# Macaron transformer block: routed feed-forward, ALiBi rotary attention, routed feed-forward

A Trainium2 kernel in Tile, and a series of changes to it. Each change is traced through the code, then its result is given.

The kernel runs a routed expert feed-forward over four token blocks, then attention over eight sequences in four head groups each, then a second routed feed-forward. Rows go to the experts by indirect DMAs issued from the Pool engine, and each 128-row tile loads its expert's weights by a register offset. From the attention until the overflow tiles of the second feed-forward, operations are first noted in a `Plan`, which records for each one its engine, cost, `due`, `needs` and the tiles it touches. `order()` simulates the engines, and `room` counts slots per tag, so that a tile is placed only when the tile it replaces has no unplaced user. The result is issued under `manual_schedule` for PE, DVE, ACT and SP, Pool instructions are chained by `behind`, and Tile adds the semaphores.

## The inputs

The reference program's inputs, by name, type and shape:

~~~text
L0_attn_x: float32 [8, 256, 128]
L0_attn_qkv_w: float32 [384, 128]
L0_attn_proj_w: float32 [128, 128]
L0_attn_proj_b: float32 [128]
L0_attn_slopes: float32 [16]
L0_ffn_router_w: float32 [128, 8]
L0_ffn_w1: float32 [8, 128, 352]
L0_ffn_v1: float32 [8, 128, 352]
L0_ffn_w2: float32 [8, 352, 128]
L0_ffn_bias: float32 [128]
~~~

## The kernel

This version passes the check below. Parts that the changes do not touch are left out, as marked.

~~~python
from contextlib import ExitStack, nullcontext
import concourse.bass as bass
import concourse.tile as tile
from concourse import mybir
from concourse.masks import make_identity
from concourse._compat import with_exitstack
F32 = mybir.dt.float32
I32 = mybir.dt.int32
U32 = mybir.dt.uint32
AF = mybir.ActivationFunctionType
ALU = mybir.AluOpType
AX = mybir.AxisListType
P = 128
D = 128
E = 8
F = 352
NB, SEQ = 8, 256
NBLK = 4
TT = 4
TB = TT * P
H, HD = 16, 8
LN_EPS = 1e-5
CUTS = (0, 112, 224)
WW = 2 * F + 3 * D
REG = NB * SEQ + P
NT = (2 * NB * SEQ + E * (P - 1)) // P
SPARE = NT - 2 * NB * SEQ // P
ROWS = E * REG + SPARE * P
RW = D + 2
TOK = NB * SEQ
LOADS = 10
MOST = NT - 3
def full_tiles(blocks):
    return (2 * TB * blocks - E * (P - 1)) // P
# ... lines 35 to 50 left out
):
# ... lines 52 to 54 left out
    const = ctx.enter_context(tc.tile_pool(name="const", bufs=1))
    res = ctx.enter_context(tc.tile_pool(name="res", bufs=1))
    work = ctx.enter_context(tc.tile_pool(name="work", bufs=2))
    PS = bass.MemoryType.PSUM
    ps_a = ctx.enter_context(tc.tile_pool(name="ps_a", bufs=4, space=PS))
    ps_b = ctx.enter_context(tc.tile_pool(name="ps_b", bufs=2, space=PS))
    ps_c = ctx.enter_context(tc.tile_pool(name="ps_c", bufs=1, space=PS))
    dram = ctx.enter_context(tc.tile_pool(name="dram", bufs=1, space=bass.MemoryType.DRAM))
    xs0 = []
    for b in range(NBLK):
        t = res.tile([P, TT, D], F32, tag=f"x0_{b}", name=f"x0_{b}")
# ... lines 66 to 69 left out
    rw = const.tile([P, E], F32, name="rw")
    nc.scalar.dma_start(rw, router_w)
    wall = const.tile([P, E, WW], F32, name="wall")
    hb = const.tile([P, D], F32, name="hb")
    pb = const.tile([P, D], F32, name="pb")
    sl = const.tile([P, H], F32, name="sl")
# ... lines 76 to 85 left out
    qkvT = const.tile([P, 3 * D], F32, name="qkvT")
    pwT = const.tile([P, D], F32, name="pwT")
    cs = const.tile([P, 2, 2, 2, HD], F32, name="cs")
# ... lines 89 to 94 left out
    blank = const.tile([P, SPARE + E, RW], F32, name="blank")
    ident = const.tile([P, P], F32, name="ident")
    make_identity(nc, ident)
    half = const.tile([P, TT], F32, name="half")
    nc.vector.memset(half, -0.5)
    before = const.tile([P, P], F32, name="before")
# ... lines 101 to 105 left out
    ones = const.tile([P, P], F32, name="ones")
    nc.gpsimd.memset(ones, 1.0)
    def counting(shape, pattern, name):
        cf = const.tile(shape, F32, name=name)
        ci = cf.bitcast(I32)
        nc.gpsimd.iota(ci, pattern=pattern, base=0, channel_multiplier=0)
        nc.vector.tensor_copy(cf, ci)
        return cf
# ... lines 114 to 117 left out
    for b in range(NBLK):
        t = const.tile([P, 2, TT, RW], F32, tag=f"rows{b}", name=f"rows{b}")
# ... lines 120 to 127 left out
    upto = const.tile([P, E, E], F32, name="upto")
# ... lines 129 to 133 left out
    mask = const.tile([P, 4], F32, name="mask")
    vpad = [const.tile([P, 2, H, 32], F32, tag=f"vp{i}", name=f"vp{i}") for i in range(3)]
    strip = 3 * P
    alibi = const.tile([P, H, strip], F32, name="alibi")
    def behind(ins, other):
        tc.add_manual_dep(
            ins if isinstance(ins, mybir.Instruction) else ins.ins, other,
            mybir.DependencyInfo(
                mybir.DependencyClass.NoSync, mybir.DependencyReason.DATA
            ),
            reason="in the order of the text",
        )
    def attention_constants(other):
        def late(ins):
            behind(ins, other)
# ... lines 149 to 153 left out
        for b in range(NBLK):
            late(keep(part0, b, xs0[b]))
            yield
        for t in vpad:
# ... lines 158 to 160 left out
        di = work.tile([P, 2 * SEQ], F32, tag="yg", name="di", bufs=4)[:, :strip].bitcast(I32)
# ... lines 162 to 165 left out
        df = work.tile([P, 2 * SEQ], F32, tag="yg", name="df", bufs=4)[:, :strip]
# ... lines 167 to 174 left out
    def run(gen):
        for _ in gen:
            pass
    ENG = mybir.EngineType
    PE, DVE, ACT, POOL, SP = ENG.PE, ENG.DVE, ENG.Activation, ENG.Pool, ENG.SP
    class Root:
        def __init__(self, make, slot=None, bufs=0, bank=False):
            self.make, self.slot, self.bufs, self.bank = make, slot, bufs, bank
            self.tile = None
            self.ops = []
        def real(self):
            if self.tile is None:
                self.tile = self.make()
            return self.tile
    class Late:
        def __init__(self, root, steps=(), region=None):
            self.root, self.steps, self.region = root, steps, region
        def __getitem__(self, idx):
            region = self.region
            if not self.steps:
                region = idx if isinstance(idx, tuple) else (idx,)
            return Late(self.root, self.steps + (("__getitem__", (idx,), {}),), region)
        def view(self, name, *a, **k):
            return Late(self.root, self.steps + ((name, a, k),), self.region)
        def rearrange(self, *a, **k):
            return self.view("rearrange", *a, **k)
        def unsqueeze(self, *a):
            return self.view("unsqueeze", *a)
        def to_broadcast(self, *a):
            return self.view("to_broadcast", *a)
        def bitcast(self, *a):
            return self.view("bitcast", *a)
        def real(self):
            t = self.root.real()
            for name, a, k in self.steps:
                t = getattr(t, name)(*a, **k)
            return t
    def real(x):
        return x.real() if isinstance(x, Late) else x
    def meet(a, b):
        if a is None or b is None:
            return True
        for i, j in zip(a, b):
            ends = []
            for x in (i, j):
                if isinstance(x, int):
                    ends.append((x, x + 1))
                else:
                    ends.append((x.start or 0, 1 << 30 if x.stop is None else x.stop))
            if ends[0][1] <= ends[1][0] or ends[1][1] <= ends[0][0]:
                return False
        return True
    class Op:
        def __init__(self, eng, us, due, lands):
            self.eng, self.us, self.due, self.lands = eng, us, due, lands
            self.calls, self.needs, self.roots = [], set(), []
            self.end = None
    class Plan:
        hop = 0.2
        def __init__(self):
            self.ops, self.one, self.due, self.needs = [], None, 0.0, []
            self.slots = {}
        def note(self, eng, us, call, reads, writes, lands=0.0):
            op = self.one
            if op is None or op.calls and op.eng is not eng:
                assert op is None
                op = Op(eng, us, self.due, lands)
                op.needs.update(self.needs)
                self.ops.append(op)
            elif not op.calls:
                op.eng = eng
            op.calls.append(call)
            for late, writing in [(x, False) for x in reads] + [(x, True) for x in writes]:
                root = late.root
                for other, region, wrote in root.ops:
                    if other is op:
                        continue
                    if root.bank and (other.eng is not eng or wrote != writing):
                        op.needs.add(other)
                    elif (wrote or writing) and meet(region, late.region):
                        op.needs.add(other)
                root.ops.append((op, late.region, writing))
                if root not in op.roots:
                    op.roots.append(root)
            return op
        def group(self, us):
            plan = self
            class Group:
                def __enter__(self):
                    plan.one = Op(None, us, plan.due, 0.0)
                    plan.one.needs.update(plan.needs)
                    plan.ops.append(plan.one)
                    return plan.one
                def __exit__(self, *_):
                    plan.one = None
            return Group()
        def room(self, op, t):
            wanted = {}
            for root in op.roots:
                if root.placed:
                    continue
                line = self.slots.setdefault(root.slot, [])
                k = len(line) + wanted.get(root.slot, 0) - root.bufs
                wanted[root.slot] = wanted.get(root.slot, 0) + 1
                if k >= len(line):
                    return None
                for o, _, _ in line[k].ops if k >= 0 else ():
                    if o.end is None:
                        return None
                    t = max(t, o.end + o.lands + (0.0 if o.eng is op.eng else self.hop))
            return t
        def order(self):
            unmet, then = {}, {op: [] for op in self.ops}
            ready = {e: {} for e in (PE, DVE, ACT, POOL, SP)}
            free = {e: 0.0 for e in ready}
            for op in self.ops:
                for root in op.roots:
                    root.placed = root.slot is None
                for o in op.needs:
                    then[o].append(op)
                unmet[op] = len(op.needs)
                if not op.needs:
                    ready[op.eng][op] = 0.0
            done = []
            while any(ready.values()):
                best = None
                for e, ops in ready.items():
                    can = []
                    for op, t in ops.items():
                        t = self.room(op, max(t, free[e]))
                        if t is not None:
                            can.append((t, op.due, len(can), op))
                    if can:
                        soon = min(can)[0] + 0.1
                        first = min((c for c in can if c[0] <= soon), key=lambda c: c[1:3])
                        if best is None or first[0] < best[0]:
                            best = first
                assert best is not None, "the plan is stuck"
                op = best[-1]
# ... lines 314 to 330 left out
        def issue(self):
            for op in self.order():
                for call in op.calls:
                    call()
    plan = None
    class Hand:
        def __init__(self, engine, eng, us):
            self.engine, self.eng, self.us = engine, eng, us
        def __getattr__(self, name):
            def call(*a, us=None, lands=0.0, **k):
                f = getattr(self.engine, name)
                if plan is None:
                    return f(*[real(x) for x in a], **{n: real(x) for n, x in k.items()})
                outs = [x for n, x in k.items() if n in ("out", "accum_out")]
                ins = [x for n, x in k.items() if n not in ("out", "accum_out")]
                (ins if "out" in k else outs).extend(a[:1])
                ins.extend(a[1:])
                return plan.note(
                    self.eng, us or self.us,
                    lambda: f(*[real(x) for x in a], **{n: real(x) for n, x in k.items()}),
                    [x for x in ins if isinstance(x, Late)],
                    [x for x in outs if isinstance(x, Late)], lands,
                )
            return call
        def do(self, us, call, reads=(), writes=(), lands=0.0):
            if plan is None:
                return call()
            return plan.note(self.eng, us, call, reads, writes, lands)
    te = Hand(nc.tensor, PE, 0.21)
    ve = Hand(nc.vector, DVE, 0.18)
    sc = Hand(nc.scalar, ACT, 0.3)
    gp = Hand(nc.gpsimd, POOL, 0.7)
    sy = Hand(nc.sync, SP, 0.5)
    def new(pool, shape, dtype, tag, name, bufs=None):
        def make():
            return pool.tile(shape, dtype, tag=tag, name=name, bufs=bufs)
        if plan is None:
            return make()
        return Late(Root(
            make, (pool.name, tag), bufs or pool.bufs, pool in (ps_a, ps_b, ps_c)
        ))
    def held(t):
        return t if isinstance(t, Late) else Late(Root(lambda: t))
    def together(us):
        return plan.group(us) if plan is not None else nullcontext()
    early = True
    def scratch(name):
        if early:
            return new(ps_a, [P, TB], F32, "A", name)
        return new(ps_c, [P, TB], F32, "C", name)
# ... lines 381 to 403 left out
    def ln_apply(xt, n, stats, xn, tag, eng):
        mv, rs = stats
        if eng is sc:
            nb = new(work, [P, TT], F32, "nb", f"nb_{tag}")
            ins = ve.scalar_tensor_tensor(nb, mv[:, :, 0], -1.0, rs, ALU.mult, ALU.mult)
            if plan is None:
                norms.append(ins.ins.name)
        for t in range(n):
            if eng is sc:
                sc.activation(
                    xn[:, t, :], xt[:, t, :], AF.Identity, bias=nb[:, t : t + 1],
                    scale=rs[:, t : t + 1], us=0.3,
                )
            else:
                eng.tensor_scalar(
                    xn[:, t, :], xt[:, t, :], mv[:, t, 0:1], rs[:, t : t + 1],
                    ALU.subtract, ALU.mult, us=0.8 if eng is gp else 0.18,
                )
    def ln_turn(xn, n, xnT, tag):
        pt = scratch(f"lnT_{tag}")[:, : n * P]
        with together(0.14 * n):
            for t in range(n):
                te.transpose(pt[:, t * P : (t + 1) * P], xn[:, t, :], ident)
        sc.copy(xnT, pt, us=0.17 + 0.1 * n)
    placed = set()
    def apart(ins, group):
        tc.declare_no_dep(ins.ins, group=group, reason="rows of their own")
        tc.add_to_no_dep_group(group, ins.ins)
        placed.add(ins.ins.name)
    class Part:
        def __init__(self, i):
            self.i = i
            self.xs = dram.tile([ROWS, RW], F32, tag=f"xs{i}", name=f"xs{i}")
            self.ys = dram.tile([2 * TOK + (SPARE + E) * P, D], F32, tag=f"ys{i}", name=f"ys{i}")
            self.next = regions
            self.taken = work.tile([P, E + 1], F32, tag="taken", name=f"taken{i}", bufs=1)
            nc.vector.memset(self.taken, 0.0)
            self.waves = 0
            self.table, self.over = {}, None
            self.xb, self.sums = {}, {}
            self.sent = []
    boths = []
    for i in range(2):
        t = const.tile([P, TT + 1, E], F32, tag=f"both{i}", name=f"both{i}")
        nc.vector.memset(t[:, TT], 0.0)
        boths.append(t)
    def no_rows(part):
        spare = part.xs[E * REG :, :].rearrange("(n p) d -> p n d", p=P)
        apart(nc.sync.dma_start(spare, blank[:, :SPARE, :]), f"xs{part.i}")
    def route(part, b, xnT, tag):
        pl = scratch(f"rl_{tag}")[:, : TT * E].rearrange("p (t e) -> p t e", e=E)
        with together(0.4):
            for t in range(TT):
                te.matmul(pl[:, t, :], xnT[:, t * P : (t + 1) * P], rw, start=True, stop=True)
        best = new(work, [P, TT, E], F32, "r_best", f"r_best_{tag}")
        whose = new(work, [P, TT, E], U32, "r_whose", f"r_whose_{tag}")
        with together(0.6):
            for t in range(TT):
                ve.max(best[:, t, :], pl[:, t, :])
        with together(0.6):
            for t in range(TT):
                ve.max_index(whose[:, t, :], best[:, t, :], pl[:, t, :])
# ... lines 466 to 477 left out
        ve.tensor_tensor(both[:, :TT], pick[:, 0], pick[:, 1], ALU.add)
        pp = scratch(f"rp_{tag}")[:, : (TT + 1) * E].rearrange("p (t e) -> p t e", e=E)
        with together(0.5):
            te.matmul(pp, before, both, start=True, stop=False)
            for t in range(TT):
                n = TT - t
                te.matmul(
                    pp[:, t + 1 :, :], ones, both[:, t : t + 1, :].to_broadcast([P, n, E]),
                    start=False, stop=(n == 1),
                )
        row = new(work, full, F32, "r_row", f"r_row_{tag}")
        ve.tensor_tensor(
            row, pp[:, :TT, :], part.next.unsqueeze(1).to_broadcast(full), ALU.add
        )
        after_b = new(work, [P, E], F32, "r_next", f"r_next_{tag}", 3)
        ve.tensor_tensor(after_b, pp[:, TT, :], part.next, ALU.add)
        part.next = after_b
        prod = new(work, pair, F32, "r_prod", f"r_prod_{tag}")
        at = new(work, [P, 2, TT], I32, "r_at", f"r_at_{tag}")
        ve.tensor_tensor(prod, pick, row.unsqueeze(1).to_broadcast(pair), ALU.mult)
        def total():
            with nc.allow_low_precision("whole numbers below 2**24"):
                nc.vector.tensor_reduce(real(at), real(prod), AX.X, ALU.add)
        ve.do(0.2, total, [prod], [at])
        sm = new(work, [P, TT], F32, "r_sm", f"r_sm_{tag}")
        ve.tensor_reduce(sm, ex, AX.X, ALU.add)
        ve.reciprocal(sm, sm)
        ve.scalar_tensor_tensor(
            rows[b][:, :, :, D + 1].rearrange("p k t -> p t k"), ex[:, :, 0:2], 0.5,
            sm.unsqueeze(2).to_broadcast([P, TT, 2]), ALU.mult, ALU.mult,
        )
        for t in range(TT):
            for k in range(2):
                def scatter(t=t, k=k):
                    apart(
                        nc.gpsimd.indirect_dma_start(
                            out=part.xs, in_=real(rows[b])[:, k, t, :], in_offset=None,
                            out_offset=bass.IndirectOffsetOnAxis(
                                ap=real(at)[:, k, t : t + 1], axis=0
                            ),
                        ),
                        f"xs{part.i}",
                    )
                op = gp.do(1.27, scatter, [rows[b], at], (), 2.4)
                if plan is not None:
                    part.sent.append(op)
                    plan.due += 0.2
    def ffn_prep(part, b, xt, stats, eng):
        i = part.i
        xnT = new(work, [P, TB], F32, "xnT", f"xnT{i}_{b}")
        xn = rows[b][:, 0, :, 0:D]
        ln_apply(xt, TT, stats, xn, f"f{i}_{b}", eng)
        if eng is sc:
            sc.copy(rows[b][:, 1, :, 0:D], xn, us=0.58)
        else:
            gp.tensor_copy(rows[b][:, 1, :, 0:D], xn, us=1.3)
        ln_turn(xn, TT, xnT, f"f{i}_{b}")
        route(part, b, xnT, f"f{i}_{b}")
    def keep(part, b, xt):
        if part.i == 0:
            xb = new(res, [P, TT, D], F32, f"xb_{b}", f"xb_{b}")
        else:
            xb = x1b[b]
        part.xb[b] = xb
        eng = gp if part.i else ve
        return eng.tensor_tensor(
            xb, xt, hb.unsqueeze(1).to_broadcast([P, TT, D]), ALU.add, us=1.3
        )
    def wave(part, n, last):
        i, w = part.i, part.waves
        part.waves += 1
        tag = f"{i}_{w}"
        def small(name, shape):
            return new(work, shape, F32, f"t_{name}", f"t_{name}{tag}", 1)
        if last:
            free = new(work, [P, E], I32, "t_free", f"t_free{i}", 1)
            ve.tensor_copy(free, part.next)
            for e in range(E):
                def pad(e=e):
                    r = nc.sync.value_load(
                        real(free)[0:1, e : e + 1], min_val=0, max_val=E * REG - P
                    )
                    own = blank[:, SPARE + e, :]
                    apart(nc.sync.dma_start(part.xs[bass.ds(r, P), :], own), f"xs{i}")
                op = sy.do(1.1, pad, [free], (), 2.0)
                if plan is not None:
                    part.sent.append(op)
        cnt = small("cnt", [P, E])
        ve.scalar_tensor_tensor(
            cnt, part.next, 0.0 if last else -float(P), regions, ALU.add, ALU.subtract
        )
        more = small("more", [P, E, 16])
        ve.tensor_tensor(
            more, cnt.unsqueeze(2).to_broadcast([P, E, 16]), steps128,
            ALU.is_gt if last else ALU.is_ge, us=0.25,
        )
        nt = small("nt", [P, E])
        ve.tensor_reduce(nt, more, AX.X, ALU.add, us=0.25)
        taken = part.taken
        left = small("left", [P, E])
        ve.tensor_tensor(left, nt, taken[:, :E], ALU.subtract)
        acc = small("acc", [P, E, E])
        ve.tensor_tensor(acc, upto, left.unsqueeze(1).to_broadcast([P, E, E]), ALU.mult)
        end = small("end", [P, E])
        ve.tensor_reduce(end, acc, AX.X, ALU.add)
        past = small("past", [P, last_wave, E])[:, :n, :]
        wide = [P, n, E]
        ve.tensor_tensor(
            past, tiles[:, :n, :], end.unsqueeze(1).to_broadcast(wide), ALU.is_ge, us=0.3
# ... lines 587 to 620 left out
    class Tiles:
        def __init__(self, part):
            self.part, self.j, self.loaded, self.most = part, 0, 0, MOST
            self.first = 0
            self.xr, self.xT, self.hT, self.w, self.ws = {}, {}, {}, {}, {}
            self.banks, self.exps = (), ()
        def where(self, eng, j, k):
            entry = real(self.part.table[j][0])[:, k]
            return eng.value_load(
                entry, min_val=0, max_val=(E - 1) * WW if k else ROWS - P
            )
# ... lines 632 to 636 left out
                def get(j=j, xr=xr):
                    row = self.where(nc.sync, j, 0)
                    ins = nc.sync.dma_start(real(xr), part.xs[bass.ds(row, P), :])
                    tc.add_to_no_dep_group(f"xs{part.i}", ins.ins)
# ... lines 641 to 645 left out
        def turn_x(self, j):
            pt = new(ps_b, [P, P], F32, "B", f"xT{self.part.i}_{j}")
            op = te.transpose(pt, self.xr[j][:, 0:D], ident, us=0.2)
            self.xT[j] = new(work, [P, P], F32, "xT", f"xTs{self.part.i}_{j}", 3)
            if plan is not None:
                op.needs.update(self.banks)
                op.roots.append(self.xT[j].root)
            sc.copy(self.xT[j], pt, us=0.27)
        def weights(self, j):
            ws = self.ws[j] = new(work, [P, 2 * F], F32, "ws", f"ws{self.part.i}_{j}")
            def get():
                w = self.where(nc.vector, j, 1)
                nc.vector.tensor_copy(real(ws), flat[:, bass.ds(w, 2 * F)])
            ve.do(0.6, get, [self.part.table[j][0]], [ws])
        def hidden(self, j):
# ... lines 661 to 663 left out
            for k, p in enumerate((pg, pv)):
                with together(0.64) as op:
                    for c in range(3):
                        at = k * F + CUTS[c]
# ... lines 668 to 679 left out
            def product():
                w = self.where(nc.tensor, j, 1)
                for c in range(3):
                    nc.tensor.matmul(
                        real(py), real(hT)[:, c, :], flat[:, bass.ds(w + 2 * F + c * D, D)],
                        start=(c == 0), stop=(c == 2),
                    )
# ... lines 687 to 689 left out
            def scatter():
                apart(
                    nc.gpsimd.indirect_dma_start(
                        out=self.part.ys, in_=real(yo), in_offset=None,
                        out_offset=bass.IndirectOffsetOnAxis(
                            ap=real(xr)[:, D : D + 1].bitcast(I32), axis=0
                        ),
                    ),
                    f"ys{i}",
                )
            gp.do(1.27, scatter, [yo, xr], (), 2.4)
        def step(self):
            j = self.j
            self.load(j + LOADS - 4)
            if j < self.most:
                self.turn_x(j)
                self.weights(j)
            if self.first <= j - 3 < self.most:
                self.second(j - 3)
            if self.first <= j - 1 < self.most:
                self.hidden(j - 1)
            self.j += 1
            return self.j < self.most + 3
        def others(self):
            _, (over,) = nc.values_load_multi_w_load_instructions(
                real(self.part.over)[0:1, :], min_val=0, max_val=1
            )
            with tc.If(over, preferred_fallthrough_block=False):
                self.j = self.first = self.most
                self.most = NT
                self.load(NT)
                while self.step():
                    pass
    def ffn_sum(part, b, q=slice(0, 2)):
        i, n = part.i, q.stop - q.start
        tag, bufs = ("et", 8) if i else ("yg", 4)
        yg = []
        for k in range(2):
            t = new(work, [P, 2 * n, D], F32, tag, f"yg{i}_{b}_{q.start}_{k}", bufs)
            ys = part.ys[TOK * k + TB * b :][:TB].rearrange("(s p t) d -> p s t d", p=P, t=2)
            (sc if k and (i or b == 0) else sy).dma_start(
                t.rearrange("p (s t) d -> p s t d", t=2), ys[:, q], us=0.5, lands=3.5
            )
            yg.append(t)
        yield
        xb = part.xb[b][:, 2 * q.start : 2 * q.stop]
        ve.tensor_tensor(yg[0], yg[0], xb, ALU.add, us=0.35 * n)
        ve.tensor_tensor(yg[0], yg[0], yg[1], ALU.add, us=0.35 * n)
        part.sums[b, q.start] = yg[0]
    part0 = Part(0)
    work0 = Tiles(part0)
    done = 0
    for b in range(NBLK):
        ffn_prep(part0, b, xs0[b], ln_stats(xs0[b], TT, f"f0_{b}", sc), sc)
        if b + 1 == NBLK:
            behind(nc.gpsimd.memset(blank, 0.0), powers[-1])
            nc.gpsimd.iota(
                blank[:, :, D : D + 1].bitcast(I32), pattern=[[P, SPARE + E], [0, 1]],
                base=2 * TOK, channel_multiplier=1,
            )
            no_rows(part0)
        n = NT if b + 1 == NBLK else max(full_tiles(b + 1), 0)
        if n > done:
            wave(part0, n - done, b + 1 == NBLK)
            work0.load(LOADS)
            done = n
    constants = attention_constants(part0.tabled)
    part1 = Part(1)
    no_rows(part1)
    while work0.step():
        if work0.j > 3:
            next(constants, None)
    run(constants)
    work0.others()
    plan = Plan()
    part0.xb = {b: held(t) for b, t in part0.xb.items()}
    rows = [held(t) for t in rows]
    boths = [held(t) for t in boths]
    vpad = [held(t) for t in vpad]
    part1.taken = held(part1.taken)
    x1b, x2, an, seqs, scored = {}, {}, {}, {}, {}
    def post1(b, eng, q=slice(0, 2)):
        tag = f"a_{b}_{q.start}"
        n = 2 * (q.stop - q.start)
        for _ in ffn_sum(part0, b, q):
            pass
        x1 = part0.sums[b, q.start]
        st = ln_stats(x1, n, tag, eng)
        xn = new(work, [P, TT, D], F32, "xnT", f"an_{tag}")[:, :n]
        if q.start == 0:
            an[b] = new(work, [P, TB], F32, "anT", f"anT_{b}")
            x1b[b] = part0.xb[b]
        ln_apply(x1, n, st, xn, tag, eng)
        gp.tensor_tensor(
            x1b[b][:, 2 * q.start : 2 * q.stop], x1, pb.unsqueeze(1).to_broadcast([P, n, D]),
            ALU.add, us=0.3 * n + 0.1,
        )
        ln_turn(xn, n, an[b][:, q.start * SEQ : q.stop * SEQ], tag)
    def att_prep(s, eng):
        blk, off = s // 2, (s % 2) * SEQ
        qT = new(work, [P, 4, SEQ], F32, "qT", f"qT_{s}")
        kT = new(work, [P, SEQ], F32, "kT", f"kT_{s}")
        vs = vpad[s % 3]
        seqs[s] = (qT, kT, vs)
        turned = []
        for t in range(2):
            pq = scratch(f"qkv_{s}_{t}")[:, : 3 * D]
            te.matmul(
                pq, an[blk][:, off + t * P : off + (t + 1) * P], qkvT, start=True, stop=True,
                us=0.62,
            )
            qk = new(work, [P, 2, H, HD], F32, "qk", f"qk_{s}_{t}")
            sc.copy(qk, pq[:, : 2 * D].rearrange("p (a h d) -> p a h d", a=2, d=HD), us=0.37)
            sc.copy(
                vs[:, t, :, 0:HD], pq[:, 2 * D :].rearrange("p (h d) -> p h d", d=HD), us=0.2
            )
            t1 = new(work, [P, 2, H, HD], F32, "t1", f"t1_{s}_{t}")
            t2 = new(work, [P, 2, H, HD], F32, "t2", f"t2_{s}_{t}")
            def tab(i, d0, d1):
                return cs[:, t, i, :, d0:d1].unsqueeze(2).to_broadcast([P, 2, H, d1 - d0])
            h2 = HD // 2
            a, c = (0.75, 0.45) if eng is gp else (0.43, 0.2)
            eng.tensor_tensor(t1, qk, tab(0, 0, HD), ALU.mult, us=a)
            eng.tensor_tensor(
                t2[:, :, :, 0:h2], qk[:, :, :, h2:HD], tab(1, 0, h2), ALU.mult, us=c
            )
            eng.tensor_tensor(
                t2[:, :, :, h2:HD], qk[:, :, :, 0:h2], tab(1, h2, HD), ALU.mult, us=c
            )
            eng.tensor_tensor(t1, t1, t2, ALU.add, us=a)
            turned.append(t1)
            plan.due += 0.4
        pts = [scratch(f"qkT_{s}_{a}")[:, :SEQ] for a in range(2)] if early else None
        if pts is None:
            pt = scratch(f"qkT_{s}")
            pts = pt[:, :SEQ], pt[:, SEQ:]
        with together(0.56):
            for a in range(2):
                for t in range(2):
                    te.transpose(
                        pts[a][:, t * P : (t + 1) * P],
                        turned[t][:, a].rearrange("p h d -> p (h d)"), ident,
                    )
        ve.tensor_copy(kT, pts[1], us=0.42)
        if early:
            for j in range(4):
                sc.activation(qT[:, j, :], pts[0], AF.Copy, scale=mask[:, j : j + 1], us=0.37)
        else:
            qa = new(work, [P, SEQ], F32, "oT", f"qa_{s}")
            sc.copy(qa, pts[0], us=0.37)
            for j in range(4):
                gp.tensor_scalar(qT[:, j, :], qa, mask[:, j : j + 1], None, ALU.mult, us=0.92)
    def group(n, s, j, o, release):
        qT, kT, vs = seqs[s]
        sb = [new(ps_a, [P, 2, SEQ], F32, "A", f"s_{s}_{j}_{i}") for i in range(4)]
        plan.due = n
        with together(1.15) as op:
            for qb in range(2):
                for i in range(4):
                    r = slice(32 * i, 32 * i + 32)
                    te.matmul(
                        sb[i][:, qb, :], qT[r, j, qb * P : (qb + 1) * P], kT[r, :],
                        start=True, stop=True,
                    )
        scored[n] = op
        least = new(work, [P, 2, 4], F32, "least", f"least_{s}_{j}")
        last, ets = [], []
        for i in range(4):
            h = 4 * i + j
            plan.due = n + 0.1 + 0.1 * i
            ex = new(work, [P, 2, SEQ], F32, "wide", f"ex_{s}_{j}_{i}", 8)
            for qb in range(2):
                ve.tensor_tensor_reduce(
                    out=ex[:, qb, :], in0=sb[i][:, qb, :],
                    in1=alibi[:, h, P * (1 - qb) : P * (1 - qb) + SEQ],
                    scale=-1.0, scalar=3.0e38, op0=ALU.add, op1=ALU.min,
                    accum_out=least[:, qb, i : i + 1], us=0.345,
                )
# ... lines 868 to 870 left out
                ))
            plan.due = n + 0.9 + 0.1 * i
            pt = new(ps_b, [P, 2, SEQ], F32, "B", f"eT_{s}_{j}_{i}")
            with together(0.53):
                for kc in range(2):
                    for qb in range(2):
# ... lines 877 to 885 left out
            ets.append(et)
        plan.due = n + 1.4
        po = new(ps_c, [P, SEQ], F32, "O", f"o_{s}_{j}")
        with together(1.07):
            for kc in range(2):
                for i in range(4):
# ... lines 892 to 896 left out
        sc.copy(og, po, us=0.37)
        plan.due = n + 1.8
        pt = new(ps_c, [P, 2, 4, 32], F32, "O", f"ogT_{s}_{j}")
        with together(0.38):
            for qb in range(2):
                te.transpose(
# ... lines 903 to 911 left out
        return last
    work1 = Tiles(part1)
    def after(s, o):
        blk, t0 = s // 2, (s % 2) * 2
        if t0 == 0:
            x2[blk] = new(res, [P, TT, D], F32, f"x0_{blk}", f"x2_{blk}")
        pt = scratch(f"oT_{s}")[:, :SEQ]
        with together(0.28):
            for qb in range(2):
                te.transpose(pt[:, qb * P : (qb + 1) * P], o[:, qb, :], ident)
        oT = new(work, [P, SEQ], F32, "oT", f"oTs_{s}")
        sc.copy(oT, pt, us=0.37)
        pp = scratch(f"pr_{s}")[:, :SEQ].rearrange("p (q d) -> p q d", d=D)
        with together(0.43):
            for qb in range(2):
                te.matmul(
                    pp[:, qb, :], oT[:, qb * P : (qb + 1) * P], pwT, start=True, stop=True
                )
        ve.tensor_tensor(
            x2[blk][:, t0 : t0 + 2, :], pp, x1b[blk][:, t0 : t0 + 2, :], ALU.add, us=0.42
        )
        if s % 2 == 0:
            return
        b = s // 2
        eng = sc if b + 1 == NBLK else gp
        st = ln_stats(x2[b], TT, f"f1_{b}", eng)
        ffn_prep(part1, b, x2[b], st, eng)
        due = plan.due
        plan.due = len(steps) + 8.0
        keep(part1, b, x2[b])
        plan.due = due
        n = NT if b + 1 == NBLK else full_tiles(b + 1)
        if n > 0:
            wave(part1, n - len(part1.table), b + 1 == NBLK)
    steps = [(s, j) for s in range(NB) for j in range(4)]
    plan.due = -9.0
    post1(0, ve, slice(0, 1))
    att_prep(0, ve)
    early = False
    last, left = (), {}
    for n, (s, j) in enumerate(steps):
        if j == 0:
            o = new(work, [P, 2, D], F32, "o", f"os_{s}", 3)
        last = group(n, s, j, o, ())
        plan.needs = [scored[n]]
        if n == 0:
            plan.due = 0.5
            post1(0, gp, slice(1, 2))
            plan.due = 1.5
            att_prep(1, ve)
        for b in range(1, NBLK):
            if n == max(0, 8 * b - 8):
                plan.due = 8.0 * b - 4
                post1(b, gp)
        if j == 0 and 1 < s + 1 < NB:
            plan.due = n + 1.5
            att_prep(s + 1, gp)
        plan.needs = []
        if j == 3:
            plan.due = n + 3.0
            after(s, o)
    work1.banks, work1.exps = (scored[n],), last
    while True:
        plan.due = len(steps) + 0.35 * work1.j
        if not work1.step():
            break
    begun = len(list(nc.cur_bb.bb.instructions))
    with tc.manual_schedule(engines={PE, DVE, ACT, SP}):
        plan.issue()
    plan = None
    last = None
    for ins in list(nc.cur_bb.bb.instructions)[begun:]:
        if ins.engine == POOL:
            if last is not None:
                behind(ins, last)
            if ins.name not in placed:
                last = ins.name
    work1.others()
    part1.xb = {b: real(t) for b, t in part1.xb.items()}
    ends = [ffn_sum(part1, b) for b in range(NBLK)]
    for e in ends:
        next(e)
    for b, e in enumerate(ends):
        for _ in e:
            pass
        (nc.scalar if b % 2 else nc.sync).dma_start(
            of[:, 2 * b : 2 * b + 2], part1.sums[b, 0].rearrange("p (s t) d -> p s t d", t=2)
        )
def _rope():
    import numpy as np
    inv = (1.0 / 10000.0 ** (np.arange(0, HD, 2, dtype=np.float32) / np.float32(HD))).astype(np.float32)
    fr = (np.arange(SEQ, dtype=np.float32)[:, None] * inv[None, :]).astype(np.float64)
    sin, cos = np.sin(fr), np.cos(fr)
    cos = np.concatenate([cos, cos], axis=1)
    sin = np.concatenate([-sin, sin], axis=1)
    scale = HD ** -0.5
    table = np.stack(
        [np.stack([cos * scale, cos], axis=1), np.stack([sin * scale, sin], axis=1)], axis=1
    )
    return np.ascontiguousarray(table.astype(np.float32))
def kernel(**inputs):
    import numpy as np
    import concourse.bacc as bacc
    from concourse.bass_utils import run_bass_kernel_spmd
    nc = bacc.Bacc("TRN2", target_bir_lowering=False, num_devices=1)
    given = {k: np.asarray(v) for k, v in inputs.items()}
    laid = {
        "x": given["L0_attn_x"],
        "qkv_wT": given["L0_attn_qkv_w"].T,
        "proj_wT": given["L0_attn_proj_w"].T,
        "proj_b": given["L0_attn_proj_b"],
        "slopes": given["L0_attn_slopes"],
        "router_w": given["L0_ffn_router_w"],
        "w1": given["L0_ffn_w1"],
# ... lines 1026 to 1031 left out
    for name, a in laid.items():
        a = np.ascontiguousarray(a)
        arrays[f"in_{name}_dram"] = a
        args.append(
            nc.dram_tensor(
# ... lines 1037 to 1039 left out
    args.append(nc.dram_tensor("out_0_dram", (NB, SEQ, D), F32, kind="ExternalOutput").ap())
    with tile.TileContext(nc) as tc:
        tile_macaron(tc, *args)
    r = run_bass_kernel_spmd(nc, [arrays], core_ids=[0])
    return r.results[0]["out_0_dram"]
~~~

## The check

Each version is built for the chip and then run in the instruction-level simulator with its race detector on. The run must end, and the outputs must be finite and agree with the reference within bounds. A version can fail by a data race (a PSUM bank conflict among them), a semaphore race, a deadlock, NaN or inf, wrong values, a read of memory that it has not written, or a refusal by the build. The simulator fills memory that was never written with NaN and refuses most reads of bytes that still belong to an earlier tile. Tile gives a tile its slot at its first write; tiles of one tag take their slots in the order in which the code first writes them, while other ready work may be reordered; a deadlock over slots is found when the kernel is built.

## Change 1, to the kernel above

~~~diff
--- before.py
+++ after.py
@@ -955,9 +955,8 @@
         last = group(n, s, j, o, ())
         plan.needs = [scored[n]]
         if n == 0:
-            plan.due = 0.5
+            plan.due, plan.pace = 0.5, 0.05
             post1(0, gp, slice(1, 2))
-            plan.due = 1.5
             att_prep(1, ve)
         for b in range(1, NBLK):
             if n == max(0, 8 * b - 8):
~~~

The change gives the operations of `att_prep(1, ve)` the same `plan.due` base of 0.5 as `post1(0, gp, slice(1, 2))`, and sets an attribute `plan.pace`. Two things are to be checked: whether `order()` can still place every operation within the slots that `room` counts, the single "C" buffer included, and whether `op.needs` alone keeps `att_prep(1, ve)` behind the second-half writes of `an[0]`.

No printed line of `Plan` reads `pace`, and the kernel above never sets it, so only the due value is live. In `order()` it enters `key=lambda c: c[1:3]`, a choice among operations that `room` has already admitted. Everything in `att_prep(1, ve)` carries `plan.needs = [scored[0]]`, so sequence 0 has finished with its `qk`, `t1` and `t2` tiles. `early` is False, so the `lnT`, `qkv` and `qkT` tiles share the "C" slot. They drain into `an[0]` (already placed) or `an[1]` (second of two slots), into `qk` and `vpad[1]`, into `kT_1` (second of two), and into `qa_1`, which only `oTs_0` can precede under "oT". No drain needs "C", so the slot always comes back.

`ln_turn` notes `sc.copy(xnT, pt, ...)` as a write of `an[0]` columns 256 to 512. `att_prep(1, ve)` is noted later, has `off` 256, and reads 256–384 and 384–512. `meet` is true for both, so the copy enters `op.needs`. An operation with needs starts outside `ready`, whatever its due.

Verdict: it passes the check.

Result: the version passed the check.

## Change 2, to the kernel above

~~~diff
--- before.py
+++ after.py
@@ -961,10 +961,10 @@
             att_prep(1, ve)
         for b in range(1, NBLK):
             if n == max(0, 8 * b - 8):
-                plan.due = 8.0 * b - 4
+                plan.due, plan.pace = 8.0 * b - 6, 0.12
                 post1(b, gp)
         if j == 0 and 1 < s + 1 < NB:
-            plan.due = n + 1.5
+            plan.due, plan.pace = n + 1.2, 0.08
             att_prep(s + 1, gp)
         plan.needs = []
         if j == 3:
~~~

The change lowers the `plan.due` values given to `post1(b, gp)` and `att_prep(s + 1, gp)`, and sets `plan.pace` beside each. Two things are to be checked: whether the earlier operations still find slots under "C", "yg", "xnT" and "anT" without a cycle of waits, and whether the noted needs still order reuse of `vpad` and `part0.xb[b]` at any `plan.due`.

No printed line of `Plan` reads `pace`, so only the lower due values act. `post1(b, gp)` carries `scored[8b-8]` in its needs and `att_prep(s + 1, gp)` carries `scored[4s]`. `scored[8]` reads `kT_2`, which stands on `scored[4]` and so on `att_prep(1)`. All four matmuls on `an[0]` have therefore ended before `post1(2)` starts. `scored[16]` frees `an[1]` in the same way through `att_prep(4)`, `scored[12]` and `att_prep(3)`, and `an[2]` is turned by then, so its "xnT" tile is free. A `ln_turn` tile of `post1` in "C" always has an "anT" slot to drain into. That of `ffn_prep` drains into "xnT", where the tile it replaces is older and its users that need "C" carry a lower `due`, so `order()` prefers them. Under "oT", `qa` replaces an older `qa`, read on Pool, or an older `oTs`, whose `pr` matmuls need only "C" and are ready before the new `t1` sums. Each `post1` call takes two of four "yg" slots, and no printed user of `x1` takes `scratch`.

`note` runs in text order, whatever the due. `att_prep(s + 3)` is noted at step 4(s+2), after the four `group` calls that take `vs` of sequence s, so overlapping users of the held `vpad` tile enter its needs. In `part0.xb[b]` the DVE add reads, the Pool add then overwrites, `after` reads, and `keep` writes with region None, for which `meet` is always true.

Verdict: it passes the check.

Result: the version passed the check.

## Change 3, to the kernel above

~~~diff
--- before.py
+++ after.py
@@ -818,7 +818,6 @@
             )
             eng.tensor_tensor(t1, t1, t2, ALU.add, us=a)
             turned.append(t1)
-            plan.due += 0.4
         pts = [scratch(f"qkT_{s}_{a}")[:, :SEQ] for a in range(2)] if early else None
         if pts is None:
             pt = scratch(f"qkT_{s}")
~~~

The change removes the 0.4 step of `plan.due` after each half of `att_prep`, so both halves and what follows share one due value. Two things are to be checked: whether both `t1` tiles of one sequence get the tag's two slots before another sequence takes one, and whether the `qkv` and `qkT` tiles pass through the single "C" slot without a cycle.

`att_prep` makes two `t1` tiles, and `work` gives the tag two slots. Every operation of `att_prep(s + 1, ...)` carries `scored[4s]` in its needs. That operation reads `kT_s`, which is copied from the `qkT` tile, whose four transposes read `turned[0]` and `turned[1]`. Both `t1` tiles of sequence s are thus written and read before sequence s+1 can start. Two tiles meet two slots, and at equal due either half may go first. `qk` and `t2` are used inside the same span.

Sequence 0 has `early` True and uses "A", with four slots. From sequence 1 on, a `qkv` tile holds "C" until ACT has copied it into `qk` and into `vs`; the last earlier readers of that `vpad` tile, if any, are in the `group` calls of sequence s-3, whose PSUM tiles lie in "A", "B" and "O". The `qkT` group needs both `t1` sums, and `room` admits it only after every copy out of the `qkv` tiles has an `end`. It drains into `kT` and `qa`; the older `kT` is read by matmuls into "A". Under "oT", `qa` replaces an older `qa`, read on Pool, or an older `oTs`, whose `pr` matmuls need only "C" and are ready before the new `t1` sums, so they take it first. No other drain of these tiles waits for "C", and the next `group` call sets `plan.due` afresh.

Verdict: it passes the check.

Result: the version passed the check.
